# A change to a kernel

A Trainium2 kernel in raw Bass. Each change is traced through the code before it is run; then its result is given, and at the end why.

## The inputs

From the reference program:

~~~python
kernel_name = 'mk_flamingo_gated_d2_seqx_r8_99fe43'
~~~

The reference program's inputs, by name, type and shape:

~~~text
x: float32 [4, 512, 128]
ctx_1024: float32 [4, 77, 128]
g_xattn: float32 [2]
g_ffn: float32 [2]
L0_xattn_Wq: float32 [128, 128]
L0_xattn_bq: float32 [128]
L0_xattn_Wkv: float32 [128, 256]
L0_xattn_bkv: float32 [256]
L0_xattn_Wp: float32 [128, 128]
L0_xattn_bp: float32 [128]
L0_ffn_router_W: float32 [128, 8]
L0_ffn_router_b: float32 [8]
L0_ffn_ln_g: float32 [8, 128]
L0_ffn_ln_b: float32 [8, 128]
L0_ffn_W1: float32 [8, 128, 512]
L0_ffn_b1: float32 [8, 512]
L0_ffn_W2: float32 [8, 512, 128]
L0_ffn_b2: float32 [8, 128]
L1_xattn_wq: float32 [128, 128]
L1_xattn_bq: float32 [128]
L1_xattn_wk: float32 [128, 128]
L1_xattn_bk: float32 [128]
L1_xattn_wv: float32 [128, 128]
L1_xattn_bv: float32 [128]
L1_xattn_wo: float32 [128, 128]
L1_xattn_bo: float32 [128]
L1_ffn_gate_w: float32 [8, 128]
L1_ffn_correction_bias: float32 [8]
L1_ffn_Wg: float32 [8, 128, 64]
L1_ffn_Wu: float32 [8, 128, 64]
L1_ffn_Wd: float32 [8, 64, 128]
L1_ffn_Wg_s: float32 [128, 64]
L1_ffn_Wu_s: float32 [128, 64]
L1_ffn_Wd_s: float32 [64, 128]
~~~

## The kernel

This version passes the check below. Parts that the changes do not touch are left out, as marked.

~~~python
import concourse.bass as bass
from concourse import mybir
from contextlib import ExitStack
F32 = mybir.dt.float32
F32R = mybir.dt.float32r
I32 = mybir.dt.int32
# ... lines 7 to 12 stand in the diff
Q = T * P
L = 2
S = 77
HD = 8
G = 4
HG = 4
H = G * HG
GW = HG * HD
KG = HG * S
C = -(-KG // P)
E = 8
FF = 512
FC = FF // P
I1 = 64
PAIRS = E // 2
# ... lines 28 to 34 left out
W1_AT, W2_AT, B1_AT, B2_AT = 0, FF, 2 * FF, 2 * FF + FC
WW = B2_AT + P
R_BK, R_BQ, R_BV, R_B1, R_LNG, R_LNB, R_GW = 0, 8, 16, 18, 50, 58, 66
ROWS = 74
CH = [(c * P) % S for c in range(C)]
def build(nc, I, out):
    ctx = ExitStack()
    with ctx:
        def sb(name, shape, dt=F32):
            return ctx.enter_context(nc.sbuf_tensor(name, shape, dt))
        def sem(name):
            return ctx.enter_context(nc.semaphore(name))
        X = sb("X", [P, B * T, P])
# ... lines 48 to 50 left out
        cols = sb("cols", [P, ROWS])
# ... lines 52 to 57 left out
        wpx = sb("wpx", [P, L, P])
        wkS = sb("wkS", [P, L, G, P])
        wqS = sb("wqS", [P, L, G, P])
# ... lines 61 to 65 left out
        rb = sb("rb", [P, E])
        cb = sb("cb", [P, E])
        rw = sb("rw", [P, E])
        w12 = sb("w12", [P, E, WW])
        wcur = sb("wcur", [P, 4, WW])
        wg1 = sb("wg1", [P, PAIRS + 1, P])
        wu1 = sb("wu1", [P, PAIRS + 1, P])
        wd1 = sb("wd1", [P, PAIRS + 1, P])
# ... lines 74 to 78 left out
        pickr = sb("pickr", [P, PAIRS, P], F32R)
# ... lines 80 to 83 left out
        Z = sb("Z", [P, 2, G, Q], F32R)
        qhi = sb("qhi", [P, G, Q], F32R)
        khi = qhi[:, :, 0:B * S]
        xT = sb("xT", [P, Q])
# ... lines 88 to 90 left out
        oT = sb("oT", [P, Q])
        st6w = sb("st6w", [P, 3 * T, 6])
        mv = sb("mv", [P, 3 * T, 2])
        ve = sb("ve", [P, 3 * T])
# ... lines 95 to 101 stand in the diff
        cmpa = sb("cmpa", [P, T, E, E])
# ... lines 103 to 106 left out
        t4 = sb("t4", [P, T])
        e2 = sb("e2", [P, T])
        ex = sb("ex", [P, T, E])
# ... lines 110 to 112 left out
        before = sb("before", [P, T + 1, E])
# ... lines 114 to 140 left out
        flatPr = Pr[:, :, :, :].rearrange("p s g q -> p (s g q)")
# ... lines 142 to 144 left out
        hid = flatPr[:, 10 * P:(10 + 2 * FC) * P].rearrange("p (i c n) -> p i c n", i=2, c=FC)
        flatW = wcur[:, :, :].rearrange("p i w -> p (i w)")
# ... lines 147 to 159 stand in the diff
        x_in = [sem(f"x_in{b}") for b in range(B)]
        ctx_in, rows_in, attw_in, small_in, w1_in, w2_in, b2_in, m1w_in = (sem(n) for n in (
            "ctx_in", "rows_in", "attw_in", "small_in", "w1_in", "w2_in", "b2_in", "m1w_in"))
        zeroed = sem("zeroed")
        consts = sem("consts")
        setup_ps, setup_sb, setup_act = sem("setup_ps"), sem("setup_sb"), sem("setup_act")
        dstep, astep, pstep = sem("dstep"), sem("astep"), sem("pstep")
        xn_ready, xt_ps, xt_sb, v_ps, v_sb, q_ps, qh_sb, z_sb = (sem(n) for n in (
# ... lines 168 to 175 stand in the diff
        scattered, idle_zero, tails_sp, tails_act = (sem(n) for n in ("scattered", "idle_zero", "tails_sp", "tails_act"))
        count_ps, table_sb, get_sb = (sem(n) for n in ("count_ps", "table_sb", "get_sb"))
        xg_in = [sem(f"xg_in{i}") for i in range(4)]
# ... lines 179 to 184 stand in the diff
            "n3_ready", "t3_ps", "t3_sb", "l3_ps", "l3_sb", "e3_sb", "c3_sb", "c3_ps", "c3h_sb", "c3l_sb"))
        g_ps, u_ps, c_ps, sg_sb, su_sb, h3_sb, y3_ps, x_out = (sem(n) for n in (
            "g_ps", "u_ps", "c_ps", "sg_sb", "su_sb", "h3_sb", "y3_ps", "x_out"))
        stored = sem("stored")
        LN = L * B
        block = ctx.enter_context(nc.Block())
        def tails(eng, experts, done):
            eng.wait_ge(table_sb, 1)
            for e in experts:
                row = eng.value_load(tailI[0:1, e:e + 1], min_val=0, max_val=E * R)
                eng.dma_start(xs_dram[bass.ds(row, P), :], zero[:, :]).then_inc(done, 16)
        @block.sync
        def _(sp):
# ... lines 198 to 200 left out
            sp.dma_start(ctx_sb[:, :, :], I["ctx_1024"].rearrange("b k d -> k b d")).then_inc(ctx_in, 16)
# ... lines 202 to 206 left out
            sp.dma_start(w12[:, :, B2_AT:B2_AT + P],
                         I["L0_ffn_b2"].rearrange("(o e) n -> o e n", o=1).broadcast_to([P, E, P])).then_inc(b2_in, 16)
            sp.wait_ge(zeroed, 4)
            for w, name in ((wg1, "L1_ffn_Wg"), (wu1, "L1_ffn_Wu")):
                sp.dma_start(w[:, 0:PAIRS, :].rearrange("p a (e i) -> p (a e) i", e=2),
                             I[name].rearrange("e d i -> d e i")).then_inc(m1w_in, 16)
                sp.dma_start(w[:, PAIRS, 0:I1], I[name + "_s"]).then_inc(m1w_in, 16)
            for two in range(2):
                sp.dma_start(wd1[I1 * two:I1 * (two + 1), 0:PAIRS, :],
                             I["L1_ffn_Wd"].rearrange("(a e) i n -> e i a n", e=2)[two]).then_inc(m1w_in, 16)
            sp.dma_start(wd1[0:I1, PAIRS, :], I["L1_ffn_Wd_s"]).then_inc(m1w_in, 16)
            sp.wait_ge(consts, 1)
            sp.dma_start(xs_dram[E * R:E * R + P, :], zero[:, :]).then_inc(idle_zero, 16)
            tails(sp, range(0, E, 2), tails_sp)
            def load_tile(i, ring):
                row = sp.value_load(offsetI[0:1, bass.ds(i, 1)], min_val=0, max_val=E * R)
                sp.dma_start(xg[:, ring, :], xs_dram[bass.ds(row, P), :]).then_inc(xg_in[ring], 16)
            sp.wait_ge(table_sb, 1)
            sp.wait_ge(scattered, 16 * 2 * B * T)
            sp.wait_ge(idle_zero, 16)
            sp.wait_ge(tails_sp, 16 * (E // 2))
            sp.wait_ge(tails_act, 16 * (E // 2))
            def store_tile(i, ring):
                sp.wait_ge(yo_sb, i + 1)
                sp.dma_start(y_dram[bass.ds(i * P, P), :], yo[:, ring, :]).then_inc(y_st[ring], 16)
            for i in range(4):
                load_tile(i, i)
            with sp.Fori(1, NT // 4) as k:
                for u in range(4):
                    sp.wait_ge(t_ps, k * 4 + (u - 3))
                    load_tile(k * 4 + u, u)
                    store_tile(k * 4 + (u - 4), u)
            for i in range(NT // 4 * 4, NT):
                sp.wait_ge(t_ps, i - 3)
# ... lines 241 to 244 left out
            for b in range(B):
                sp.wait_ge(x_out, b + 1)
# ... lines 247 to 249 left out
        M1W = 16 * 7
        @block.gpsimd
        def _(pool):
            n = [0]
            def link(ins):
                n[0] += 1
                ins.then_inc(pstep, 1)
                pool.wait_ge(pstep, n[0])
# ... lines 258 to 293 left out
            link(pool.iota(tileI[:, :], pattern=[[1, NT]], base=0, channel_multiplier=0))
# ... lines 295 to 301 stand in the diff
            link(pool.memset(mpad[:, :, :], 0.0))
            link(pool.memset(gpad[:, :, :], 0.0))
            pool.tensor_copy(pickr[:, :, :], pick[:, :, :]).then_inc(consts, 1)
            def keys(s):
                l, b = divmod(s, B)
                pool.wait_ge(setup_sb, 3 + l)
                if s >= 2:
                    pool.wait_ge(s_ps, G * C * (s - 1))
                for g in range(G):
                    o = K4[:, s % 2, g, 0:KG].rearrange("p (h k) -> p h k", h=HG)
                    k = kst[:, l, g, S * b:S * (b + 1)]
                    pool.tensor_tensor(o, k.unsqueeze(1).broadcast_to([P, HG, S]),
                                       maskK[:, g, :].unsqueeze(2).broadcast_to([P, HG, S]),
                                       ALU.mult).then_inc(k4_ready, 1)
            def add_bias(s):
                l, b = divmod(s, B)
                if l == 0:
                    pool.wait_ge(setup_sb, 5)
# ... lines 320 to 352 stand in the diff
            def gather(b):
                for t in range(T):
                    for k, dst in enumerate((y1, y2)):
                        pool.indirect_dma_start(
                            out=dst[:, T * b + t, :], in_=y_dram, out_offset=None,
# ... lines 358 to 372 stand in the diff
            bkv = I["L0_xattn_bkv"].rearrange("(g h x) -> g h x", g=G, h=HG)
# ... lines 374 to 384 left out
            eng.dma_start(rows[R_LNG:R_LNG + E, :], I["L0_ffn_ln_g"]).then_inc(rows_in, 16)
            eng.dma_start(rows[R_LNB:R_LNB + E, :], I["L0_ffn_ln_b"]).then_inc(rows_in, 16)
            eng.dma_start(rows[R_GW:R_GW + E, :], I["L1_ffn_gate_w"]).then_inc(rows_in, 16)
# ... lines 388 to 396 left out
            eng.dma_start(rb[:, :], I["L0_ffn_router_b"].rearrange("(o n) -> o n", o=1).broadcast_to([P, E])).then_inc(small_in, 16)
            eng.dma_start(cb[:, :], I["L1_ffn_correction_bias"].rearrange("(o n) -> o n", o=1).broadcast_to([P, E])).then_inc(small_in, 16)
# ... lines 399 to 409 left out
            def x_copy(s):
                eng.wait_ge(xt_ps, s + 1)
                eng.activation(xT[:, :], ps[:, F, :], ACT.Copy).then_inc(xt_sb, 1)
            def q_upper(s, g):
                l = s // B
# ... lines 415 to 421 stand in the diff
                if s >= 2:
                    eng.wait_ge(s_ps, G * C * (s - 1))
                eng.activation(Z[3 * GW:3 * GW + H, s % 2, :, :],
                               ps[3 * GW:3 * GW + H, F, :].unsqueeze(1).broadcast_to([H, G, Q]),
                               ACT.Copy).then_inc(mz_sb, 1)
            def exps(s, c, g):
                i = G * C * s + G * c + g
                n = C * s + c
                eng.wait_ge(s_ps, i + 1)
                if n >= 2 and g == 0:
                    eng.wait_ge(pv_done, n - 1)
                eng.activation(Pr[:, n % 2, g, :], ps[:, S0 + i % 2, :], ACT.Exp, scale=SCALE).then_inc(p_sb, 1)
            def route_copy(b):
                eng.wait_ge(xa_ps, b + 1)
                eng.activation(xaT[:, :], ps[:, RB, :], ACT.Copy).then_inc(xa_sb, 1)
# ... lines 437 to 462 stand in the diff
                for g in range(G):
# ... lines 464 to 491 stand in the diff
            tails(eng, range(1, E, 2), tails_act)
# ... lines 493 to 503 left out
                    gelu(k * 4 + u, u % 2, u % 4)
# ... lines 505 to 514 stand in the diff
                return nc.tensor.matmul(o, w, x, start=start, stop=stop)
            pe.wait_ge(pstep, 2)
            pe.wait_ge(rows_in, 16 * 18)
            nc.tensor.transpose(ps[:, F, 0:ROWS], rows[:, :], ident[0:ROWS, 0:ROWS]).then_inc(setup_ps, 1)
# ... lines 519 to 537 left out
            def front_x(s):
                pe.wait_ge(xn_ready, s + 1)
                if s % B:
                    pe.wait_ge(mz_sb, s)
                for t in range(T):
                    ins = nc.tensor.transpose(ps[:, F, P * t:P * (t + 1)], xn[:, T * (s % B) + t, :], ident[:, :])
# ... lines 544 to 551 stand in the diff
                ins.then_inc(v_ps, 1)
            def front_q(s, g):
# ... lines 554 to 566 stand in the diff
                    if t == 0:
                        pe.wait_ge(k4_ready, G * s + g + 1)
                    if j < 3:
                        pe.wait_ge(z_sb, G * (s + 1))
                    else:
                        pe.wait_ge(mx_done, T * G * s + j - 2)
                    mm(ps[:, F + j % 3, 0:KG], Z[0:3 * GW, s % 2, g, P * t:P * (t + 1)],
                       K4[0:3 * GW, s % 2, g, 0:KG]).then_inc(mx_ps, 1)
            def front_m(s):
                pe.wait_ge(mx_done, T * G * (s + 1))
                for t in range(T):
                    ins = mm(ps[:, F, P * t:P * (t + 1)], mpad[:, t, :], ident[:, :])
                ins.then_inc(mt_ps, 1)
            def scores(s, c, g):
# ... lines 581 to 588 stand in the diff
            def pv(s, c):
                n = C * s + c
                pe.wait_ge(p_sb, G * (n + 1))
# ... lines 592 to 600 stand in the diff
                        ins = nc.tensor.matmul(ps[cols_g, bank, :], w[:, cols_g], Pr[:, n % 2, g, :],
                                               start=c == 0, stop=c == C - 1, tile_position=(0, GW * g))
                ins.then_inc(pv_done, 1)
            def w1_bias(s):
                pe.wait_ge(mx_done, T * G * min(s + 2, B))
                pe.wait_ge(w1_in, 16 * E)
                for e in (2 * s, 2 * s + 1):
                    for c in range(FC):
                        i = FC * (e % 2) + c
                        ins = mm(ps[:, F + 2, i:i + 1], w12[:, e, W1_AT + P * c:W1_AT + P * (c + 1)], cols[:, R_LNB + e:R_LNB + e + 1])
                ins.then_inc(b1_ps, 1)
# ... lines 612 to 618 stand in the diff
                    ins = nc.tensor.transpose(ps[:, bank, P * t:P * (t + 1)], src(t), ident[:, :])
                ins.then_inc(done, 1)
            def route_x(b):
# ... lines 622 to 625 left out
            def route_logits(b):
# ... lines 627 to 630 left out
            def route_places(b):
# ... lines 632 to 635 left out
            def mix_x(b):
                pe.wait_ge(n3_ready, b + 1)
                if b:
                    pe.wait_ge(c3l_sb, b)
                else:
                    pe.wait_ge(get_sb, 1)
                transposed(RB, lambda t: xn[:, T * b + t, :], t3_ps)
# ... lines 643 to 680 stand in the diff
                front_x(s0)
                front_v(s0)
                for g in range(G):
                    front_q(s0, g)
                for t in range(T):
# ... lines 686 to 729 stand in the diff
            route_places(B - 1)
            pe.wait_ge(row_sb, B)
            mm(ps[:, RB, 0:E], ones[:, :], before[:, T, :]).then_inc(count_ps, 1)
# ... lines 733 to 773 left out
            tile_out(i - 1, (i - 1) % 2, (i - 1) % 4)
# ... lines 775 to 784 stand in the diff
            def link(ins):
                n[0] += 1
                ins.then_inc(dstep, 1)
                dve.wait_ge(dstep, n[0])
# ... lines 789 to 805 left out
            def scaled(m, dst, src, at=0):
                for t in range(m):
                    ins = dve.tensor_scalar(dst(t), src(t), mv[:, t, 0:1], rs[:, at + t:at + t + 1], ALU.subtract, ALU.mult)
                return ins
# ... lines 810 to 876 left out
            def v_mask(s):
                dve.wait_ge(v_ps, s + 1)
                if s >= 2:
                    dve.wait_ge(pv_done, C * (s - 1))
                dve.tensor_tensor(V4[:, s % 2, :, :], ps[:, F + 1, 0:C * P].rearrange("p (c n) -> p c n", c=C),
                                  maskV[:, :, :], ALU.mult).then_inc(v_sb, 1)
            def z_rows(s, g):
                l = s // B
# ... lines 885 to 891 stand in the diff
            def maxima(s, t):
                for g in range(G):
                    j = G * t + g
                    dve.wait_ge(mx_ps, T * G * s + j + 1)
                    at = 3 * GW + HG * g
                    dve.tensor_reduce(mpad[:, t, at:at + HG], ps[:, F + j % 3, 0:KG].rearrange("p (h k) -> p h k", h=HG),
                                      AX.X, ALU.max).then_inc(mx_done, 1)
            def normalise(s):
                dve.wait_ge(pv_done, C * (s + 1))
                link(dve.reciprocal(rden[:, :], ps[:, D, :]))
# ... lines 902 to 915 stand in the diff
                j = R_B1 + 2 * FC * s
                dve.tensor_tensor(w12[:, 2 * s:2 * s + 2, B1_AT:B1_AT + FC],
                                  ps[:, F + 2, 0:2 * FC].rearrange("p (e c) -> p e c", e=2),
# ... lines 919 to 932 stand in the diff
            def route_choice(b):
# ... lines 934 to 944 left out
                dve.tensor_tensor(t4[:, :], t4[:, :], l1[:, :], ALU.subtract).then_inc(dif_sb, 1)
# ... lines 946 to 952 left out
            def route_rows(b):
# ... lines 954 to 964 left out
                link(dve.tensor_scalar(w_first[:, b, :], l1[:, :], tg[:, 2:3], None, ALU.mult))
                link(dve.tensor_tensor(w_second[:, b, :], w_first[:, b, :], e2[:, :], ALU.mult))
# ... lines 967 to 976 stand in the diff
                link(dve.tensor_tensor(lg[:, :, :], ex[:, :, :], cb[:, :].unsqueeze(1).broadcast_to([P, T, E]), ALU.add))
                two = lg[:, :, :].rearrange("p t (g e) -> p t g e", e=2)
                link(dve.tensor_tensor(gsc[:, :, :], two[:, :, :, 0], two[:, :, :, 1], ALU.add))
                ranks(gsc[:, :, :], E // 2, rank[:, :, 0:E // 2])
                link(dve.tensor_scalar(gsc[:, :, :], rank[:, :, 0:E // 2], 2.0, None, ALU.is_lt))
                link(dve.tensor_tensor(two, two, gsc[:, :, :].unsqueeze(3).broadcast_to([P, T, E // 2, 2]), ALU.mult))
                ranks(lg[:, :, :], E, rank[:, :, :])
                link(dve.tensor_scalar(rank[:, :, :], rank[:, :, :], 4.0, None, ALU.is_lt))
                link(dve.tensor_tensor(ex[:, :, :], ex[:, :, :], rank[:, :, :], ALU.mult))
                link(dve.tensor_reduce(t4[:, :], ex[:, :, :], AX.X, ALU.add))
# ... lines 987 to 1015 stand in the diff
                for y, w in ((y1, w_first), (y2, w_second)):
                    for t in range(T):
                        x = X[:, T * b + t, :]
                        ins = dve.scalar_tensor_tensor(out=x, in0=y[:, T * b + t, :], scalar=w[:, b, t:t + 1], in1=x,
                                                       op0=ALU.mult, op1=ALU.add)
                    if y is y1:
                        link(ins)
                ins.then_inc(combined, 1)
                dve.wait_ge(combined, b + 1)
                norm(T, lambda t: xn[:, T * b + t, :], lambda t: X[:, T * b + t, :]).then_inc(xn_ready, 1)
            def attention(l):
                s0 = l * B
# ... lines 1028 to 1030 left out
                if l == 0:
                    for b in range(1, B):
                        dve.wait_ge(x_in[b], 16)
                    norm(3 * T, lambda t: xn[:, T + t, :], lambda t: X[:, T + t, :]).then_inc(xn_ready, 3)
                else:
# ... lines 1036 to 1070 stand in the diff
            dve.wait_ge(count_ps, 1)
            link(dve.tensor_copy(count[:, :], ps[:, RB, 0:E]))
# ... lines 1073 to 1130 left out
            tile_x(i + 1, (i + 1) % 2)
# ... lines 1132 to 1143 stand in the diff
        "L1_xattn_bk", "L1_xattn_wv", "L1_xattn_bv", "L1_xattn_wo", "L1_xattn_bo", "L1_ffn_gate_w",
# ... lines 1145 to 1160 left out
~~~

## The check

Each version is built for the chip and then run in the instruction-level simulator with its race detector on. The run must end, and the outputs must be finite and agree with the reference within bounds. A version can fail by a data race, a semaphore race, a deadlock, NaN or inf, wrong values, a read of memory that it has not written, or a refusal by the build. The simulator fills memory that was never written with NaN and refuses most reads of bytes that still belong to an earlier tile.

## Change 1, to the kernel above

~~~diff
--- before.py
+++ after.py
@@ -7,6 +7,7 @@
 ALU = mybir.AluOpType
 ACT = mybir.ActivationFunctionType
 AX = mybir.AxisListType
+HP = 64
 P = 128
 B = 4
 T = 4
@@ -95,7 +96,7 @@
         rs = sb("rs", [P, 3 * T])
         rt = sb("rt", [P, 3 * T])
         xa = sb("xa", [P, T, P])
-        xh = sb("xh", [P, T, P])
+        xh = sb("xh", [P, 2, T, P])
         xaT = sb("xaT", [P, Q])
         lg = sb("lg", [P, T, E])
         lw = sb("lw", [P, T, E])
@@ -147,13 +148,16 @@
         y1 = flatW[:, 0:N].rearrange("p (t n) -> p t n", n=P)
         y2 = flatW[:, N:2 * N].rearrange("p (t n) -> p t n", n=P)
         gpad = sb("gpad", [P, T, P])
-        cwT = sb("cwT", [P, Q], F32R)
-        x3T = xaT
+        cwT = sb("cwT", [P, B // 2, Q], F32R)
         w2flat = w12[:, :, :].rearrange("p e w -> p (e w)")
-        hT = w2flat[:, 0:(PAIRS + 1) * Q].rearrange("p (a q) -> p a q", q=Q)
-        sg = w2flat[:, (PAIRS + 1) * Q:(PAIRS + 3) * Q].rearrange("p (a q) -> p a q", q=Q)
+        part = lambda i, m, mem: mem[:, i * Q:(i + m) * Q].rearrange("p (a q) -> p a q", q=Q)
+        x3T = part(0, B, w2flat)
+        hT = part(B, 2 * (PAIRS + 1), w2flat)
+        sg = part(0, 2, flatPr)
         ps = ctx.enter_context(nc.psum_tensor("ps", [P, 8, 512], F32))
         S0, O, D, F, RB = 0, 2, 3, 4, 7
+        QB = (F, F + 2, F + 1, F)
+        G3, U3, C3, Y3 = 0, F, F + 2, O
         TX, HB, YB = 0, 2, 4
         xs_dram = nc.dram_tensor("expert_rows", [(E + 1) * R, P], F32).ap()
         y_dram = nc.dram_tensor("expert_out", [NT * P, P], F32).ap()
@@ -168,8 +172,8 @@
             "xn_ready", "xt_ps", "xt_sb", "v_ps", "v_sb", "q_ps", "qh_sb", "z_sb"))
         k4_ready, mx_ps, mx_done, mt_ps, mz_sb = (sem(n) for n in (
             "k4_ready", "mx_ps", "mx_done", "mt_ps", "mz_sb"))
-        s_ps, p_sb, pv_done, o_read, ot_sb, proj_ps, res_done = (sem(n) for n in (
-            "s_ps", "p_sb", "pv_done", "o_read", "ot_sb", "proj_ps", "res_done"))
+        s_ps, p_sb, pv_done, ot_sb, proj_ps, res_done = (sem(n) for n in (
+            "s_ps", "p_sb", "pv_done", "ot_sb", "proj_ps", "res_done"))
         b1_ps, b1_sb, w1_scaled, bias_sb = (sem(n) for n in ("b1_ps", "b1_sb", "w1_scaled", "bias_sb"))
         xa_ready, xa_ps, xa_sb, lg_ps, dif_sb, e2_sb, both_sb, place_ps, row_sb = (sem(n) for n in (
             "xa_ready", "xa_ps", "xa_sb", "lg_ps", "dif_sb", "e2_sb", "both_sb", "place_ps", "row_sb"))
@@ -179,6 +183,7 @@
         y_st = [sem(f"y_st{i}") for i in range(4)]
         t_ps, xg_sb, wc_sb, h_ps, a_sb, y_ps, yo_sb = (sem(n) for n in (
             "t_ps", "xg_sb", "wc_sb", "h_ps", "a_sb", "y_ps", "yo_sb"))
+        gates_zero = sem("gates_zero")
         gathered = [sem(f"gathered{i}") for i in range(B)]
         combined = sem("combined")
         n3_ready, t3_ps, t3_sb, l3_ps, l3_sb, e3_sb, c3_sb, c3_ps, c3h_sb, c3l_sb = (sem(n) for n in (
@@ -295,7 +300,7 @@
             link(pool.tensor_copy(tileno[:, :], tileI[:, :]))
             link(pool.memset(before[:, 0, :], 0.0))
             link(pool.memset(pick[:, :, :], 0.0))
-            for r in (0, 32):
+            for r in (0, 32, 64, 96):
                 m = pick[r:r + E, :, :].rearrange("p a (e i) -> p a e i", e=2)
                 link(pool.affine_select(out=m, in_=m, compare_op=ALU.not_equal, fill=1.0, base=0,
                                         pattern=[[-2, PAIRS], [-1, 2], [0, I1]], channel_multiplier=1))
@@ -320,33 +325,26 @@
                 pool.wait_ge(xn_ready, s + 1)
                 xb = X[:, T * b:T * (b + 1), :]
                 pool.tensor_tensor(xb, xb, bpx[:, l, :].unsqueeze(1).broadcast_to([P, T, P]), ALU.add).then_inc(bias_sb, 1)
-            def scale_w1(s):
-                pool.wait_ge(b1_ps, s + 1)
-                for e in (2 * s, 2 * s + 1):
-                    w = w12[:, e, W1_AT:W1_AT + FF]
-                    pool.tensor_scalar(w, w, cols[:, R_LNG + e:R_LNG + e + 1], None, ALU.mult).then_inc(w1_scaled, 1)
             def scatter(b):
                 for t in range(T):
                     if t == 0:
                         pool.wait_ge(row_sb, b + 1)
                     for k in range(2):
                         pool.indirect_dma_start(
-                            out=xs_dram, in_=xh[:, t, :], in_offset=None,
+                            out=xs_dram, in_=xh[:, b % 2, t, :], in_offset=None,
                             out_offset=bass.IndirectOffsetOnAxis(ap=rowI[:, k, b, t:t + 1], axis=0),
                         ).then_inc(scattered, 16)
             keys(0)
             keys(1)
             add_bias(0)
-            for s in range(B):
-                if s >= 1:
-                    keys(s + 1)
+            add_bias(1)
+            keys(2)
+            for s in range(1, B):
                 if s + 1 < B:
                     add_bias(s + 1)
-                if s >= 1:
-                    scatter(s - 1)
-                scale_w1(s)
+                keys(s + 2)
+                scatter(s - 1)
             scatter(B - 1)
-            keys(B + 1)
             pool.wait_ge(get_sb, 1)
             for u in range(4):
                 pool.wait_ge(y_st[u], 16 * len(range(u, NT, 4)))
@@ -358,15 +356,15 @@
                             in_offset=bass.IndirectOffsetOnAxis(ap=getI[:, k, T * b + t:T * b + t + 1], axis=0),
                         ).then_inc(gathered[b], 16)
             gather(0)
+            pool.memset(cwT[:, :, :].bitcast(F32), 0.0).then_inc(gates_zero, 1)
             gather(1)
             add_bias(B)
             add_bias(B + 1)
             gather(2)
             gather(3)
-            for s in range(B, 2 * B):
-                if B + 1 < s + 1 < 2 * B:
-                    keys(s + 1)
-                    add_bias(s + 1)
+            for s in range(B + 1, 2 * B - 1):
+                keys(s + 1)
+                add_bias(s + 1)
         @block.scalar
         def _(eng):
             eng.wait_ge(zeroed, 2)
@@ -415,7 +413,7 @@
                 eng.wait_ge(q_ps, G * s + g + 1)
                 if s >= 1:
                     eng.wait_ge(z_sb, G * (s - 1) + g + 1)
-                eng.activation(qhi[GW:2 * GW, g, :], ps[GW:2 * GW, F + g % 3, :], ACT.Identity,
+                eng.activation(qhi[GW:2 * GW, g, :], ps[GW:2 * GW, QB[g], :], ACT.Identity,
                                bias=cols[GW:2 * GW, R_BQ + G * l + g:R_BQ + G * l + g + 1]).then_inc(qh_sb, 1)
             def m_rows(s):
                 eng.wait_ge(mt_ps, s + 1)
@@ -437,26 +435,26 @@
             def route_exp(b):
                 eng.wait_ge(dif_sb, b + 1)
                 eng.activation(e2[:, :], t4[:, :], ACT.Exp).then_inc(e2_sb, 1)
+            def scale_w1(s):
+                eng.wait_ge(b1_ps, s + 1)
+                for e in (2 * s, 2 * s + 1):
+                    w = w12[:, e, W1_AT:W1_AT + FF]
+                    eng.activation(w, w, ACT.Copy, scale=cols[:, R_LNG + e:R_LNG + e + 1]).then_inc(w1_scaled, 1)
             def mix_copy(b):
                 eng.wait_ge(t3_ps, b + 1)
-                if b:
-                    eng.wait_ge(u_ps, b * (PAIRS + 1))
-                eng.activation(x3T[:, :], ps[:, RB, :], ACT.Copy).then_inc(t3_sb, 1)
+                eng.activation(x3T[:, b, :], ps[:, RB, :], ACT.Copy).then_inc(t3_sb, 1)
             def mix_exp(b):
                 eng.wait_ge(l3_sb, b + 1)
                 eng.activation(ex[:, :, :], lw[:, :, :], ACT.Exp).then_inc(e3_sb, 1)
             def mix_gates(b):
                 eng.wait_ge(c3_ps, b + 1)
-                if b:
-                    eng.wait_ge(c_ps, b * PAIRS)
-                eng.activation(cwT[0:E, :], ps[0:E, RB, :], ACT.Copy).then_inc(c3h_sb, 1)
-            def mix_silu(b):
-                for a in range(PAIRS + 1):
-                    i = b * (PAIRS + 1) + a
-                    eng.wait_ge(g_ps, i + 1)
-                    if i >= 2:
-                        eng.wait_ge(su_sb, i - 1)
-                    eng.activation(sg[:, i % 2, :], ps[:, S0, :], ACT.Silu).then_inc(sg_sb, 1)
+                at = b % 2 * HP
+                eng.activation(cwT[at:at + E, b // 2, :], ps[at:at + E, RB, :], ACT.Copy).then_inc(c3h_sb, 1)
+            def mix_silu(i):
+                eng.wait_ge(g_ps, i + 1)
+                if i >= 2:
+                    eng.wait_ge(su_sb, i - 1)
+                eng.activation(sg[:, i % 2, :], ps[:, G3 + i % 2, :], ACT.Silu).then_inc(sg_sb, 1)
             def attention(l):
                 s0 = l * B
                 x_copy(s0)
@@ -464,28 +462,30 @@
                     q_upper(s0, g)
                 m_rows(s0)
                 for s in range(s0, s0 + B):
-                    more = s + 1 < s0 + B
-                    rb = s - s0 - 1 if s > s0 else None
+                    more, prev = s + 1 < s0 + B, s > s0
+                    p = s - s0 - 1
                     for i in range(G * C):
                         exps(s, i // G, i % G)
-                        if more and i == 0:
+                        if more and i == 1:
                             x_copy(s + 1)
-                        if more and i == 5:
+                        if more and i == 3:
                             q_upper(s + 1, 0)
-                        if rb is not None and i == 5:
-                            (route_copy if l == 0 else mix_copy)(rb)
-                        if more and i in (6, 7):
-                            q_upper(s + 1, i - 5)
+                            q_upper(s + 1, 1)
+                        if prev and i == 7:
+                            (route_copy if l == 0 else mix_copy)(p)
                         if more and i == 7:
+                            q_upper(s + 1, 2)
                             q_upper(s + 1, 3)
-                        if rb is not None and i == (9 if l == 0 else 7):
-                            (route_exp if l == 0 else mix_exp)(rb)
-                        if l == 1 and rb is not None and i == 9:
-                            mix_gates(rb)
+                        if l == 1 and prev and i == 7:
+                            mix_exp(p)
                     if more:
                         m_rows(s + 1)
-                    if l == 1 and rb is not None:
-                        mix_silu(rb)
+                    if l == 0:
+                        if prev:
+                            route_exp(p)
+                        scale_w1(s)
+                    elif prev:
+                        mix_gates(p)
             attention(0)
             route_copy(B - 1)
             route_exp(B - 1)
@@ -505,10 +505,16 @@
             gelu(NT - 2, (NT - 2) % 2, (NT - 2) % 4)
             gelu(NT - 1, (NT - 1) % 2, (NT - 1) % 4)
             attention(1)
+            PA = PAIRS + 1
+            for i in range(2):
+                mix_silu(i)
             mix_copy(B - 1)
             mix_exp(B - 1)
+            for i in range(2, PA):
+                mix_silu(i)
             mix_gates(B - 1)
-            mix_silu(B - 1)
+            for i in range(PA, B * PA):
+                mix_silu(i)
         @block.tensor
         def _(pe):
             def mm(o, w, x, start=True, stop=True):
@@ -544,8 +550,6 @@
                 ins.then_inc(xt_ps, 1)
             def front_v(s):
                 l, b = divmod(s, B)
-                if s % B >= 2:
-                    pe.wait_ge(res_done, s - 1)
                 rep = ctxT[:, b, :, :].rearrange("p r k -> p (r k)")
                 for c in range(C):
                     ins = mm(ps[:, F + 1, P * c:P * (c + 1)], rep[:, CH[c]:CH[c] + P], wv[:, l, :])
@@ -554,13 +558,13 @@
                 l = s // B
                 if g == 0:
                     pe.wait_ge(xt_sb, s + 1)
-                if g == 1:
+                if g == 1 and 2 <= s < B:
+                    pe.wait_ge(b1_sb, s - 1)
+                if g == 2:
                     pe.wait_ge(v_sb, s + 1)
-                if g == 2 and 2 <= s < B:
-                    pe.wait_ge(b1_sb, s - 1)
                 if g == 3:
                     pe.wait_ge(z_sb, G * s + 1)
-                mm(ps[:, F + g % 3, :], wqS[:, l, g, :], xT[:, :]).then_inc(q_ps, 1)
+                mm(ps[:, QB[g], :], wqS[:, l, g, :], xT[:, :]).then_inc(q_ps, 1)
             def front_mx(s, t):
                 for g in range(G):
                     j = G * t + g
@@ -581,8 +585,6 @@
                 i = G * C * s + G * c + g
                 if c == 0 and g == 0:
                     pe.wait_ge(mz_sb, s + 1)
-                if s > B + 1 and c == 0 and g < 2:
-                    pe.wait_ge(su_sb, (s - B - 1) * (PAIRS + 1))
                 if i >= 2:
                     pe.wait_ge(p_sb, i - 1)
                 mm(ps[:, S0 + i % 2, :], K4[:, s % 2, g, P * c:P * (c + 1)], Z[:, s % 2, g, :]).then_inc(s_ps, 1)
@@ -592,9 +594,7 @@
                 if c == 0:
                     pe.wait_ge(v_sb, s + 1)
                     if s:
-                        pe.wait_ge(o_read, s)
-                    if s > B + 1:
-                        pe.wait_ge(x_out, s - B - 1)
+                        pe.wait_ge(res_done, s)
                 for bank, w in ((O, V4[:, s % 2, c, :]), (D, maskV[:, c, :])):
                     for g in range(G):
                         cols_g = slice(GW * g, GW * (g + 1))
@@ -612,7 +612,7 @@
             def project(s):
                 pe.wait_ge(ot_sb, s + 1)
                 for t in range(T):
-                    ins = mm(ps[:, F + 1, P * t:P * (t + 1)], oT[:, P * t:P * (t + 1)], wpx[:, s // B, :])
+                    ins = mm(ps[:, D, P * t:P * (t + 1)], oT[:, P * t:P * (t + 1)], wpx[:, s // B, :])
                 ins.then_inc(proj_ps, 1)
             def transposed(bank, src, done):
                 for t in range(T):
@@ -643,38 +643,34 @@
             def mix_logits(b):
                 pe.wait_ge(t3_sb, b + 1)
                 for t in range(T):
-                    ins = mm(ps[:, RB, E * t:E * (t + 1)], x3T[:, P * t:P * (t + 1)], cols[:, R_GW:R_GW + E])
+                    ins = mm(ps[:, RB, E * t:E * (t + 1)], x3T[:, b, P * t:P * (t + 1)], cols[:, R_GW:R_GW + E])
                 ins.then_inc(l3_ps, 1)
             def mix_gates(b):
                 pe.wait_ge(c3_sb, b + 1)
                 transposed(RB, lambda t: gpad[:, t, :], c3_ps)
-            def mix(b, last_slot):
-                if b == 0:
-                    pe.wait_ge(m1w_in, M1W)
-                for a in range(PAIRS + 1):
-                    i = b * (PAIRS + 1) + a
+            def mix_pair(i):
+                b, a = divmod(i, PAIRS + 1)
+                if i >= 2:
+                    pe.wait_ge(sg_sb, i - 1)
+                mm(ps[:, G3 + i % 2, :], wg1[:, a, :], x3T[:, b, :]).then_inc(g_ps, 1)
+                if i >= 2:
+                    pe.wait_ge(su_sb, i - 1)
+                mm(ps[:, U3 + i % 2, :], wu1[:, a, :], x3T[:, b, :]).then_inc(u_ps, 1)
+                if a < PAIRS:
                     if a == 0:
-                        pe.wait_ge(p_sb, G * C * (last_slot + 1))
-                        pe.wait_ge(o_read, last_slot + 1)
+                        pe.wait_ge(c3l_sb, b + 1)
                     if i:
-                        pe.wait_ge(sg_sb, i)
-                    mm(ps[:, S0, :], wg1[:, a, :], x3T[:, :]).then_inc(g_ps, 1)
-                    if i:
-                        pe.wait_ge(su_sb, i)
-                    mm(ps[:, S0 + 1, :], wu1[:, a, :], x3T[:, :]).then_inc(u_ps, 1)
-                    if a < PAIRS:
-                        if a == 0:
-                            pe.wait_ge(c3l_sb, b + 1)
-                        if i:
-                            pe.wait_ge(h3_sb, i)
-                        mm(ps[:, O, :], pickr[:, a, :], cwT[:, :]).then_inc(c_ps, 1)
+                        pe.wait_ge(h3_sb, i)
+                    half = slice(b % 2 * HP, b % 2 * HP + HP)
+                    mm(ps[:, C3, :], pickr[half, a, :], cwT[half, b // 2, :]).then_inc(c_ps, 1)
+            def mix_out(b):
                 pe.wait_ge(h3_sb, (b + 1) * (PAIRS + 1))
-                if b:
-                    pe.wait_ge(x_out, b)
+                if b >= 2:
+                    pe.wait_ge(x_out, b - 1)
                 for t in range(T):
                     for a in range(PAIRS + 1):
-                        ins = mm(ps[:, D, P * t:P * (t + 1)], hT[:, a, P * t:P * (t + 1)], wd1[:, a, :],
-                                 a == 0, a == PAIRS)
+                        ins = mm(ps[:, Y3 + b % 2, P * t:P * (t + 1)], hT[:, b % 2 * (PAIRS + 1) + a, P * t:P * (t + 1)],
+                                 wd1[:, a, :], a == 0, a == PAIRS)
                 ins.then_inc(y3_ps, 1)
             def attention(l):
                 s0 = l * B
@@ -686,44 +682,53 @@
                     front_mx(s0, t)
                 front_m(s0)
                 for s in range(s0, s0 + B):
-                    n = s + 1 if s + 1 < s0 + B else None
-                    rb = s - s0 - 1 if s > s0 else None
-                    sc = iter([(s, i // G, i % G) for i in range(G * C)])
-                    step = lambda k=1: [scores(*next(sc)) for _ in range(k)]
-                    front = lambda f, *a: n is not None and f(n, *a)
-                    side = lambda f: rb is not None and f(rb)
-                    step()
-                    front(front_x)
-                    step()
-                    front(front_v)
-                    step(2)
-                    front(front_q, 0)
-                    step()
-                    side(route_x if l == 0 else mix_x)
-                    step()
-                    front(front_q, 1)
-                    step()
-                    front(front_q, 2)
-                    step()
-                    front(front_q, 3)
-                    side(route_logits if l == 0 else mix_logits)
+                    n, more, prev = s + 1, s + 1 < s0 + B, s > s0
+                    p = s - s0 - 1
+                    scores(s, 0, 0)
+                    scores(s, 0, 1)
+                    if more:
+                        front_x(n)
+                    if prev:
+                        project(s - 1)
+                    scores(s, 0, 2)
+                    scores(s, 0, 3)
+                    if more:
+                        front_v(n)
+                        front_q(n, 0)
+                        front_q(n, 1)
+                    scores(s, 1, 0)
+                    scores(s, 1, 1)
                     pv(s, 0)
-                    front(front_mx, 0)
-                    step(2)
+                    scores(s, 1, 2)
+                    scores(s, 1, 3)
+                    if prev:
+                        (route_x if l == 0 else mix_x)(p)
+                    if more:
+                        front_q(n, 2)
+                        front_q(n, 3)
+                    if prev:
+                        (route_logits if l == 0 else mix_logits)(p)
+                    if more:
+                        front_mx(n, 0)
+                    scores(s, 2, 0)
                     pv(s, 1)
-                    front(front_mx, 1)
-                    side(route_places if l == 0 else mix_gates)
-                    step()
-                    front(front_mx, 2)
-                    step()
-                    pv(s, 2)
-                    front(front_mx, 3)
-                    front(front_m)
+                    if more:
+                        front_mx(n, 1)
+                    scores(s, 2, 1)
+                    if more:
+                        front_mx(n, 2)
+                    scores(s, 2, 2)
+                    if more:
+                        front_mx(n, 3)
+                    scores(s, 2, 3)
+                    if more:
+                        front_m(n)
                     if l == 0:
                         w1_bias(s)
-                    project(s)
-                    if l == 1 and rb is not None:
-                        mix(rb, s)
+                    pv(s, 2)
+                    if prev:
+                        (route_places if l == 0 else mix_gates)(p)
+                project(s)
             attention(0)
             route_x(B - 1)
             route_logits(B - 1)
@@ -775,10 +780,23 @@
             tile_out(i, i % 2, i % 4)
             pe.wait_ge(yo_sb, NT)
             attention(1)
+            PA = PAIRS + 1
+            pe.wait_ge(m1w_in, M1W)
+            pe.wait_ge(p_sb, G * C * LN)
+            pe.wait_ge(res_done, LN)
+            mix_pair(0)
+            mix_pair(1)
             mix_x(B - 1)
             mix_logits(B - 1)
+            for i in range(2, PA):
+                mix_pair(i)
             mix_gates(B - 1)
-            mix(B - 1, 2 * B - 1)
+            for b in range(1, B):
+                for i in range(b * PA, (b + 1) * PA):
+                    mix_pair(i)
+                    if i == b * PA:
+                        mix_out(b - 1)
+            mix_out(B - 1)
         @block.vector
         def _(dve):
             n = [0]
@@ -885,7 +903,7 @@
                 dve.wait_ge(qh_sb, G * s + g + 1)
                 if s >= 2:
                     dve.wait_ge(s_ps, G * C * (s - 1))
-                dve.scalar_tensor_tensor(out=Z[0:3 * GW, s % 2, g, :], in0=ps[0:3 * GW, F + g % 3, :],
+                dve.scalar_tensor_tensor(out=Z[0:3 * GW, s % 2, g, :], in0=ps[0:3 * GW, QB[g], :],
                                          scalar=cols[0:3 * GW, R_BQ + G * l + g:R_BQ + G * l + g + 1],
                                          in1=qhi[0:3 * GW, g, :].bitcast(F32),
                                          op0=ALU.add, op1=ALU.subtract).then_inc(z_sb, 1)
@@ -902,14 +920,12 @@
                 if s:
                     dve.wait_ge(proj_ps, s)
                 dve.tensor_tensor(oT[:, :], ps[:, O, :], rden[:, :], ALU.mult).then_inc(ot_sb, 1)
-                dve.wait_ge(ot_sb, s + 1)
-                dve.tensor_copy(rt[:, :], rs[:, :]).then_inc(o_read, 1)
             def residual(s):
                 l, b = divmod(s, B)
                 xb = X[:, T * b:T * (b + 1), :]
                 dve.wait_ge(proj_ps, s + 1)
                 dve.wait_ge(bias_sb, s + 1)
-                ins = dve.tensor_tensor(xb, xb, ps[:, F + 1, :].rearrange("p (t n) -> p t n", t=T), ALU.add)
+                ins = dve.tensor_tensor(xb, xb, ps[:, D, :].rearrange("p (t n) -> p t n", t=T), ALU.add)
                 ins.then_inc(res_done, 1)
             def b1_copy(s):
                 dve.wait_ge(b1_ps, s + 1)
@@ -919,14 +935,14 @@
                                   cols[:, j:j + 2 * FC].rearrange("p (e c) -> p e c", e=2), ALU.add).then_inc(b1_sb, 1)
             def route_norms(b):
                 dve.wait_ge(res_done, b + 1)
-                if b:
-                    dve.wait_ge(scattered, 16 * 2 * T * b)
+                if b >= 2:
+                    dve.wait_ge(scattered, 16 * 2 * T * (b - 1))
                 moments(T, lambda t: X[:, T * b + t, :])
                 link(dve.scalar_tensor_tensor(out=ve[:, T:2 * T], in0=ve[:, 0:T], scalar=EPS, in1=mv[:, 0:T, 1],
                                               op0=ALU.mult, op1=ALU.add))
                 rsqrt(2 * T)
                 scaled(T, lambda t: xa[:, t, :], lambda t: X[:, T * b + t, :]).then_inc(xa_ready, 1)
-                link(scaled(T, lambda t: xh[:, t, :], lambda t: X[:, T * b + t, :], T))
+                link(scaled(T, lambda t: xh[:, b % 2, t, :], lambda t: X[:, T * b + t, :], T))
                 xb = X[:, T * b:T * (b + 1), :]
                 link(dve.scalar_tensor_tensor(out=xb, in0=xa[:, :, :], scalar=tg[:, 2:3], in1=xb,
                                               op0=ALU.mult, op1=ALU.add))
@@ -967,10 +983,11 @@
             def mix_norm(b):
                 dve.wait_ge(res_done, B + b + 1)
                 norm(T, lambda t: xn[:, T * b + t, :], lambda t: X[:, T * b + t, :]).then_inc(n3_ready, 1)
-            def mix_choice(b):
+            def mix_logits(b):
                 dve.wait_ge(l3_ps, b + 1)
                 dve.tensor_scalar(lw[:, :, :], ps[:, RB, 0:T * E].rearrange("p (t e) -> p t e", t=T),
                                   -1.0, 88.0, ALU.mult, ALU.min).then_inc(l3_sb, 1)
+            def mix_choice(b):
                 dve.wait_ge(e3_sb, b + 1)
                 link(dve.tensor_scalar(ex[:, :, :], ex[:, :, :], 1.0, None, ALU.add))
                 link(dve.reciprocal(ex[:, :, :], ex[:, :, :]))
@@ -987,29 +1004,33 @@
                 link(dve.tensor_scalar(t4[:, :], t4[:, :], 1e-20, None, ALU.add))
                 link(dve.reciprocal(t4[:, :], t4[:, :]))
                 link(dve.tensor_scalar(t4[:, :], t4[:, :], ROUTED_SCALE, None, ALU.mult))
-                dve.tensor_tensor(gpad[:, :, 0:E], ex[:, :, :], t4[:, :].unsqueeze(2).broadcast_to([P, T, E]),
+                at = b % 2 * HP
+                dve.tensor_tensor(gpad[:, :, at:at + E], ex[:, :, :], t4[:, :].unsqueeze(2).broadcast_to([P, T, E]),
                                   ALU.mult).then_inc(c3_sb, 1)
             def mix_gates(b):
                 dve.wait_ge(c3h_sb, b + 1)
-                dve.tensor_tensor(cwT[32:32 + E, :], ps[0:E, RB, :], cwT[0:E, :].bitcast(F32),
+                at = b % 2 * HP
+                dve.tensor_tensor(cwT[at + 32:at + 32 + E, b // 2, :], ps[at:at + E, RB, :],
+                                  cwT[at:at + E, b // 2, :].bitcast(F32),
                                   ALU.subtract).then_inc(c3l_sb, 1)
-            def mix(b):
-                for a in range(PAIRS + 1):
-                    i = b * (PAIRS + 1) + a
-                    dve.wait_ge(sg_sb, i + 1)
-                    dve.wait_ge(u_ps, i + 1)
-                    if b:
-                        dve.wait_ge(y3_ps, b)
-                    dve.tensor_tensor(hT[:, a, :], sg[:, i % 2, :], ps[:, S0 + 1, :], ALU.mult).then_inc(su_sb, 1)
-                    dve.wait_ge(su_sb, i + 1)
-                    if a < PAIRS:
-                        dve.wait_ge(c_ps, b * PAIRS + a + 1)
-                        dve.tensor_tensor(hT[:, a, :], hT[:, a, :], ps[:, O, :], ALU.mult).then_inc(h3_sb, 1)
-                    else:
-                        dve.tensor_copy(rt[:, 0:1], rs[:, 0:1]).then_inc(h3_sb, 1)
+            def mix_pair(i):
+                b, a = divmod(i, PAIRS + 1)
+                h = hT[:, b % 2 * (PAIRS + 1) + a, :]
+                dve.wait_ge(sg_sb, i + 1)
+                dve.wait_ge(u_ps, i + 1)
+                if b >= 2:
+                    dve.wait_ge(y3_ps, b - 1)
+                dve.tensor_tensor(h, sg[:, i % 2, :], ps[:, U3 + i % 2, :], ALU.mult).then_inc(su_sb, 1)
+                dve.wait_ge(su_sb, i + 1)
+                if a < PAIRS:
+                    dve.wait_ge(c_ps, b * PAIRS + a + 1)
+                    dve.tensor_tensor(h, h, ps[:, C3, :], ALU.mult).then_inc(h3_sb, 1)
+                else:
+                    dve.tensor_copy(rt[:, 0:1], rs[:, 0:1]).then_inc(h3_sb, 1)
+            def mix_residual(b):
                 dve.wait_ge(y3_ps, b + 1)
                 xb = X[:, T * b:T * (b + 1), :]
-                dve.scalar_tensor_tensor(out=xb, in0=ps[:, D, :].rearrange("p (t n) -> p t n", t=T),
+                dve.scalar_tensor_tensor(out=xb, in0=ps[:, Y3 + b % 2, :].rearrange("p (t n) -> p t n", t=T),
                                          scalar=tg[:, 3:4], in1=xb, op0=ALU.mult, op1=ALU.add).then_inc(x_out, 1)
             def combine(b):
                 dve.wait_ge(gathered[b], 16 * 2 * T)
@@ -1036,35 +1057,33 @@
                     combine(1)
                 for t in range(T):
                     maxima(s0, t)
+                def finish(s):
+                    normalise(s)
+                    if l == 0:
+                        b1_copy(s)
+                    residual(s)
+                    (route_norms if l == 0 else mix_norm)(s - s0)
                 for s in range(s0, s0 + B):
-                    more = s + 1 < s0 + B
-                    rb = s - s0 - 1 if s > s0 else None
+                    more, prev = s + 1 < s0 + B, s > s0
+                    p = s - s0 - 1
+                    if prev:
+                        finish(s - 1)
                     if more:
                         v_mask(s + 1)
                         for g in range(G):
                             z_rows(s + 1, g)
-                    if rb is not None:
-                        (route_choice if l == 0 else mix_choice)(rb)
+                    if l == 1 and prev:
+                        mix_logits(p)
                     if more:
-                        maxima(s + 1, 0)
-                        maxima(s + 1, 1)
-                    if rb is not None:
-                        (route_rows if l == 0 else mix_gates)(rb)
-                    if more:
-                        maxima(s + 1, 2)
-                    normalise(s)
-                    if more:
-                        maxima(s + 1, 3)
-                    residual(s)
-                    if l == 0:
-                        b1_copy(s)
-                        route_norms(s)
-                    else:
-                        if rb is not None:
-                            mix(rb)
-                        if s + 2 < s0 + B:
-                            combine(s + 2 - s0)
-                        mix_norm(s - s0)
+                        for t in range(T):
+                            maxima(s + 1, t)
+                    if prev:
+                        (route_choice if l == 0 else mix_choice)(p)
+                    if l == 1 and s + 2 < s0 + B:
+                        combine(s + 2 - s0)
+                    if prev:
+                        (route_rows if l == 0 else mix_gates)(p)
+                finish(s)
             attention(0)
             route_choice(B - 1)
             route_rows(B - 1)
@@ -1132,12 +1151,23 @@
             for i in range(NT - 3, NT):
                 tile_out(i, i % 2, i % 4, i // 4)
             dve.wait_ge(yo_sb, NT)
-            dve.memset(cwT[:, :].bitcast(F32), 0.0)
             combine(0)
             attention(1)
+            PA = PAIRS + 1
+            mix_pair(0)
+            mix_logits(B - 1)
+            mix_pair(1)
+            for i in range(2, PA):
+                mix_pair(i)
             mix_choice(B - 1)
+            mix_pair(PA)
             mix_gates(B - 1)
-            mix(B - 1)
+            mix_residual(0)
+            for i in range(PA + 1, B * PA):
+                mix_pair(i)
+                if i % PA == 0:
+                    mix_residual(i // PA - 1)
+            mix_residual(B - 1)
 _INS = ["x", "ctx_1024", "g_xattn", "g_ffn", "L0_xattn_Wq", "L0_xattn_bq", "L0_xattn_Wkv", "L0_xattn_bkv",
         "L0_xattn_Wp", "L0_xattn_bp", "L0_ffn_router_W", "L0_ffn_router_b", "L0_ffn_ln_g", "L0_ffn_ln_b",
         "L0_ffn_W1", "L0_ffn_b1", "L0_ffn_W2", "L0_ffn_b2", "L1_xattn_wq", "L1_xattn_bq", "L1_xattn_wk",
~~~

### Trace

1. Hunks in order.
   - `HP = 64`; `xh` gains a two-deep axis; `cwT` gains a `B // 2` axis; `x3T` becomes a view of `w12`, where `hT` moves and doubles, and `sg` becomes a view of `Pr`.
   - `QB = (4, 6, 5, 4)`; G3 is banks 0 and 1, U3 banks 4 and 5, C3 bank 6, Y3 banks 2 and 3.
   - `o_read` goes and `gates_zero` comes.
   - `pick` is filled at rows 0, 32, 64 and 96.
   - Pool: new order of `keys`, `add_bias` and `scatter`; `scale_w1` leaves; the `cwT` memset arrives.
   - ACT: new slot order, `scale_w1` added, `mix_silu` per pair.
   - PE: new slot order, `project` goes to bank D, `mix` is split into `mix_pair` and `mix_out` after attention(1).
   - DVE: `finish(s-1)` opens slot s; the mix loop moves to the tail.

2. Views. `WW` = 512+512+4+128 = 1156, so `w12` holds 8*1156 = 9248 columns. `x3T` takes 0..2047 and `hT` takes 2048..7167; both fit and are disjoint. `sg` takes columns 0..1023 of `Pr` (at least 2*4*512 = 4096 by its indexing). Could `x3T` land on weights still in use? The first `mix_copy(0)` needs `t3_ps`, from `mix_x(0)`, which PE issues after `pe.wait_ge(yo_sb, NT)`, so the expert phase is over. Could `sg` overwrite probabilities? `mix_silu(0)` waits `g_ps` 1, from a matmul issued after the last `pv`. The Trainium skill's TensorE page states that matmuls complete in program order, so the `Pr` reads are finished.

3. Space: `xh` and `cwT` each grow 2048 bytes per partition. The total cannot be formed from printed lines.

4. `gates_zero` is incremented and no line waits on it. Does anything order the Pool memset before ACT writes `cwT[at:at+E]`? Pool issues memset, `gather(1)`, then `add_bias(B)`, whose `tensor_tensor` increments `bias_sb`. DVE `residual(4)` waits `bias_sb >= 5`, then `mix_norm(0)`, `n3_ready`, `mix_x`, and so on to `c3_ps`. On each Q7 core the memset share precedes the add share, and the add's completion needs all eight cores. So `bias_sb` 5 carries the memset, and the unused semaphore is harmless.

5. `cwT` contents. b = 0,1,2,3 use (rows 0, col 0), (64, 0), (0, 1), (64, 1): no reuse, so the removed `c_ps` wait is not needed. Low parts go to `at+32`. `gpad` keeps the other half's older gates, but ACT copies only `at:at+E`. `pickr[half]` and `cwT[half]` both start at 0 or 64 with 64 rows, a legal row position; unwritten rows are zero on both sides. DVE's subtract takes one PSUM input and one SBUF input at `at`.

6. Bank D. `pv(s,·)` fills O and D; `normalise` links the reciprocal of D and then writes `oT`; `project(s)` waits `ot_sb` s+1 and writes D; `residual` reads D and increments `res_done`; `pv(s+1, 0)` waits `res_done` s+1. This replaces `o_read`, because `residual` follows `normalise` on DVE. No accumulation group in D is open while `project` writes: `project(s-1)` precedes `pv(s,0)`.

7. Banks 4..6. `front_q(n,0)` on bank 4 waits `xt_sb`; g=1 on bank 6 waits `b1_sb >= n-1`; g=2 on bank 5 waits `v_sb`; g=3 on bank 4 waits `z_sb` 4n+1. For n=2, `b1_sb >= 1` covers `b1_copy(0)`. For n=3 it covers `b1_copy(1)`. Does `w1_bias(3)` overwrite bank 6 before `b1_copy(2)`? There is no `front_q` in slot 3, but `pv(3,0)` waited `res_done` 3, and `finish(2)` runs `b1_copy` ahead of `residual`. `w1_bias(3)` is issued later, so the bank is free.

8. Slot deadlock, layer 0, s=1. PE: scores 0,1; `front_x(2)`; `project(0)` waits `ot_sb` 1, which DVE gives first in `finish(0)` from `pv_done` 3. ACT after exp 1 does `x_copy(2)`, which unblocks `front_q(2,0)`; after exp 3 it takes g=0,1, both issued before scores(1,0). PE `pv(1,0)` waits `res_done` 1, after `proj_ps` 1. `route_x(0)` follows scores(1,3), and ACT's `route_copy(0)` follows exp 7. `front_q(2,2)` waits `v_mask(2)`, after `finish(0)`. `exps(1,2,0)` needs `pv_done` 4, which is `pv(1,0)`, already issued. ACT's `route_exp(0)` waits `dif_sb`, from `route_choice(0)` after the maxima. `scale_w1(1)` waits `b1_ps` 2, issued ahead of `pv(1,2)`. No cycle.

9. Pool order. `keys(2)` waits `s_ps` 12, `keys(3)` waits 24, each reached before the slot whose `front_mx` needs it. `scatter(0)` waits `row_sb` 1 in slot 1. `route_norms(2)` waits `scattered` 128, i.e. scatter(0), which guards `xh` half 0; `route_norms(3)` waits 256. `add_bias(3)` precedes `keys(4)`, and `residual(3)` comes later. `keys(5)` waits 48 and then `scatter(2)`: nothing in slot 3 needs scatter(2). In layer 1, `keys(6)` and `keys(7)` run as before, and `add_bias(6)` needs `combine(2)` in slot 4.

10. `scale_w1` on ACT: in-place Copy with a per-partition scale; the ScalarE page allows a `[128,1]` scale pointer. PE's `w1_bias` reads finish before `b1_ps`. Two increments per s, 8 in all, as before.

11. Layer 1 slot. ACT at i=7: `mix_copy(p)`, `q_upper` 2 and 3, `mix_exp(p)`. PE emits `front_q(n,2)`, `front_q(n,3)` and then `mix_logits(p)`; DVE does `z_rows` and then `mix_logits(p)`. The orders agree. ACT `mix_gates(p)` waits `c3_ps` at the slot's end, after DVE's `mix_choice(p)`. RB is next written by `mix_x`, which waits `c3l_sb`.

12. Tail. PE waits `p_sb` 96 and `res_done` 8, so banks 0 to 6 are idle.
   - Pair 0: g, u, c. Pair 1: the c matmul waits `h3_sb` 1, from DVE pair 0. Then `mix_x(3)` and `mix_logits(3)`; ACT has done silu 0 and 1 and then copies, so DVE's `mix_logits(3)` passes.
   - Pairs 2..4 wait `sg_sb` and `su_sb` i-1 and `h3_sb` i. DVE then runs `mix_choice(3)` and PE `mix_gates(3)`.
   - Pair 5 waits `h3_sb` 5. ACT runs `mix_gates(3)` before silu 5; DVE runs pair 5, `mix_gates(3)`, `mix_residual(0)`. PE's `mix_out(0)` follows pair 5.
   - Pair 10: DVE waits `y3_ps` 1 before reusing `hT` slots 0..4. Pair 15 waits 2. `mix_out(2)` waits `x_out` 1 and `mix_out(3)` waits 2. Pair 19 has no c, and `h3_sb` ends at 20. No cycle.
   - `c_ps` target `b*PAIRS+a+1`: pair 5 gives 5 and pair 18 gives 16. Correct.

13. `sg` slot i%2 is rewritten after `su_sb` i-1, i.e. pair i-2 consumed. G3 waits `sg_sb` i-1, U3 waits `su_sb` i-1. In `mix_out` each t finishes its five matmuls before the next start flag, so no open group is cleared.

14. Weighing. No fault was found. The riskiest new access is ACT's write into `cwT` without a wait on `gates_zero`; it is closed by `dve.wait_ge(bias_sb, s + 1)` in `residual`. What remains is the unseen space total and the builder's acceptance of `Copy` with a pointer scale. The forecast is a pass.

Verdict before the run: it passes the check (chance of passing: 77 in 100).

### Result

The version failed with a semaphore race.

~~~text
SemaphoreRace: DVE (I-3480) waits for semaphore $152 scattered >= 128, which can be met by Pool (I-525) (incremented it to 16), Pool (I-528) (incremented it to 32), Pool (I-531) (incremented it to 48), Pool (I-534) (incremented it to 64), Pool (I-537) (incremented it to 80), Pool (I-540) (incremented it to 96), Pool (I-543) (incremented it to 112), Pool (I-546) (incremented it to 128) and also by Pool (I-559) (incremented it to 144), Pool (I-562) (incremented it to 160), Pool (I-565) (incremented it to 176), Pool (I-568) (incremented it to 192), Pool (I-571) (incremented it to 208), Pool (I-574) (incremented it to 224), Pool (I-577) (incremented it to 240), Pool (I-580) (incremented it to 256): on hardware the wait may pass after either.
~~~

## Trying a fix

`route_norms(2)` waits `scattered >= 128`, which should mean the eight DMAs of `scatter(0)`. The message's second group, 144 to 256, is `scatter(1)`. Pool issues it once `row_sb` reaches 2, and DVE gives that in `route_rows(1)`, ahead of `finish(2)`. Nothing orders its completions after those of `scatter(0)`, so a mixture can fill the count while `xh` half 0 is still being read. Change 1 set this off by waiting for `16 * 2 * T * (b - 1)` instead of all scatters issued. `route_norms(3)` has the same slip at 256, with `scatter(2)` in flight. A repair can put each scatter's increments after the counted ones. A Pool wait inside `scatter` covers both waits without touching SP's total. Step 9 took the count as proof. The `gathered` and `y_st` waits already have separate semaphores.

~~~diff
--- before.py
+++ after.py
@@ -327,4 +327,6 @@
                 pool.tensor_tensor(xb, xb, bpx[:, l, :].unsqueeze(1).broadcast_to([P, T, P]), ALU.add).then_inc(bias_sb, 1)
             def scatter(b):
+                if b:
+                    pool.wait_ge(scattered, 16 * 2 * T * b)
                 for t in range(T):
                     if t == 0:
~~~

Before `scatter(b)` Pool now sees every earlier increment, so 128 and 256 have one meaning each. DVE still need not wait for the latest scatter, and both halves of `xh` stay in use. Outstanding scatters finish by themselves, so the new wait closes no cycle, and no count or space total moves. The remaining risk is a second fault in layer 1 or the tail, such as the unwaited `gates_zero`; a pass is still likelier. Chance of passing: 77 in 100.

The patched version passed the check.

The run confirms that ordering each scatter behind the earlier ones removes the race; the patched version was not run on a chip. It cures the fault with more order than needed. The scatters of consecutive batches, which change 1 let overlap, are now kept apart by the Pool wait. A separate semaphore for each half of `xh`, with the waits of DVE and SP split to match, would distinguish the batches without that wait (not run). `if b:` also makes `scatter(3)` wait for 384, although no `route_norms` wait follows it. That part could be dropped, but no run tested it alone. The absent wait on `gates_zero` did not stop the run.

## Why change 1 failed

A wait for at least a count of DMA increments is safe from an increment it did not count only if that increment is ordered after the wait, or after the increments that were counted. The second scatter's were ordered after neither. In the passing kernel, `route_norms(b)` waited for every scatter issued so far, and the rows for `scatter(b)` were made after that wait.

The chip is exposed too: the DMA page of the Trainium skill says that the engines finish independently and that a later DMA's increments can fill the count of an earlier one. `xh` half 0 could then be overwritten while an earlier DMA still reads it (not run).

The trace in hindsight. Step 9 went wrong at "`route_norms(2)` waits `scattered` 128, i.e. scatter(0)": it assumed that increments arrive in issue order. The two hunks `in_=xh[:, b % 2, t, :]` and `16 * 2 * T * (b - 1)`, read together, show that the wait now lags one batch while all batches share one counter. Step 14's "No fault was found" falls with it.

Step 4 calls the unused `gates_zero` harmless. Its chain through `bias_sb` was not contradicted, and the patched version, which leaves it alone, passed.

Step 12 says that pairs 2..4 wait for `h3_sb` i. Pair 4 does not, because on PE that wait stands under `if a < PAIRS:`. The failure does not turn on this.

Step 8's no-cycle claim is borne out for the order it traced: the patched version keeps it on every engine, adds only the Pool wait, and its run ended.

To carry over. When a change turns single into double buffering and relaxes a wait on a semaphore shared by several DMAs, list every increment that can be in flight at the wait. If any belongs to a later batch and is not ordered after the counted ones, the threshold does not prove that the earlier batch landed.
